# A change to a kernel

A Trainium2 kernel in raw Bass. Each change is traced through the code before it is run; then its result is given, and at the end why.

## The inputs

The reference program's inputs, by name, type and shape:

~~~text
x: float32 [16, 256, 512]
ctx_1024: float32 [16, 256, 256]
fside_BxSx2_0: float32 [16, 256, 2]
g_xattn: float32 [1]
g_ffn: float32 [1]
L0_xattn_Wq: float32 [512, 512]
L0_xattn_Wkv: float32 [256, 1024]
L0_xattn_Wout: float32 [512, 512]
L0_xattn_bout: float32 [512]
L0_ffn_gate_w: float32 [512, 8]
L0_ffn_up_w: float32 [512, 2048]
L0_ffn_down_w: float32 [2048, 512]
L0_ffn_expert_weight: float32 [512, 512]
L0_ffn_ln_gamma: float32 [512]
L0_ffn_ln_beta: float32 [512]
~~~

## The kernel

This version passes the check below. Parts that the changes do not touch are left out, as marked.

~~~python
from contextlib import ExitStack
import numpy as np
import concourse.bass as bass
from concourse import mybir
from concourse.alu_op_type import AluOpType as ALU
F32 = mybir.dt.float32
F32R = mybir.dt.float32r
ACT = mybir.ActivationFunctionType
AX = mybir.AxisListType
P = 128
B, S, D = 16, 256, 512
CD = 256
NH, HD = 32, 16
INTER, NEXP = 2048, 8
EPS = 1e-5
ROPE_BASE = 10000.0
POS = 2
HALF = HD // POS // 2
ANG = POS * HALF
TT = S // P
KC = D // P
CC = CD // P
NT = B * TT
STEPS = NH // 2
GROUPS = NH // 4
SCALE = 1.0 / float(np.sqrt(HD))
MC = INTER // P
BLK = 512
NB = B * S // BLK
UT = BLK // P
INC = 16
Q_PARTS = (0, 1, 0)
K_PARTS = (0, 0, 1)
ROWS_A = 3 * HD
ROWS_B = ROWS_A + 2
STACK_DMAS = 2 * len(Q_PARTS) * 2
PASSES = ((0, 0), (1, 0), (0, 1))
PREP_JOBS = ("K0", "X0", "Q0", "kT0", "qT0", "X1", "Q1", "K1", "qT1", "kT1")
PREP_SPLITS = tuple(job for job in PREP_JOBS if job[0] == "X" or job[1] == "T")
ROPES = tuple(job for job in PREP_JOBS if job[0] in "QK")
MID_JOBS = ("m0", "V0", "V1", "m1")
V_DONE = MID_JOBS.index("V1") + 1
POOL_ORDER = (0, "K0", "Q0", 1, "Q1", "K1")
TAIL_JOBS = ("a00", "a10", "a01", "a11", "aT0", "O0", "aT1", "O1")
LN_AT = (0, 5)
LATE = (0, 0, 0, 0, 0, 0, 0, 0, 0, 0, 0, 0, 0, 0, 0, 0)
SLOTS = {
    (0, 1): ["p:K0"], (1, 0): ["t:a01"], (1, 1): ["p:X0"], (2, 0): ["t:a11"], (2, 1): ["p:Q0<"],
    (3, 0): ["n:m1"], (3, 1): ["p:Q0"], (4, 0): ["t:aT0"], (4, 1): ["p:kT0"], (5, 0): ["p:qT0"],
    (5, 1): ["t:O0<"], (6, 0): ["p:X1"], (6, 1): ["t:O0"], (7, 1): ["p:Q1<"], (8, 0): ["t:aT1"],
    (8, 1): ["p:Q1"], (9, 0): ["m:m0"], (9, 1): ["p:K1"], (10, 0): ["p:qT1"], (10, 1): ["t:O1<"],
    (11, 0): ["p:kT1"], (11, 1): ["t:O1"], (12, 1): ["m:V0"], (13, 0): ["h:a00"], (13, 1): ["m:V1"],
    (14, 0): ["h:a10"],
}
def jobs_of(kinds):
    return [(x[0], x[2:]) for at in sorted(SLOTS) for x in SLOTS[at] if x[0] in kinds and x[-1] != "<"]
assert [x for _, x in jobs_of("p")] == list(PREP_JOBS)
assert jobs_of("th") == [("t", x) for x in TAIL_JOBS[2:]] + [("h", x) for x in TAIL_JOBS[:2]]
assert jobs_of("mn") == [("n", MID_JOBS[-1])] + [("m", x) for x in MID_JOBS[:-1]]
CUT = [x[2:-1] for items in SLOTS.values() for x in items if x[-1] == "<"]
def some(count):
    return not isinstance(count, int) or count > 0
def within(b):
    return not isinstance(b, int) or 0 <= b < B
def flamingo_gated(nc, x, ctxT, posT, g_x, g_f, wq, wkv, wout, bout, gate, up, down, wexp, gamma, beta, out):
    xt_d = x.rearrange("b (t p) d -> (b t) p d", p=P)
    out_d = out.rearrange("b (t p) d -> (b t) p d", p=P)
    ctx_d = ctxT.rearrange("b (c p) s -> b p c s", p=P)
    qk_d = [[[nc.dram_tensor(f"{x}T_{'hl'[part]}_{par}", [D, S], F32, kind="Internal").ap() for part in range(2)]
             for x in "qk"] for par in range(2)]
    x1_d = nc.dram_tensor("x1_scratch", [NT, P, D], F32, kind="Internal").ap()
    with ExitStack() as stack:
        def sem(name):
            return stack.enter_context(nc.semaphore(name))
        def bank(name, shape):
            return stack.enter_context(nc.psum_tensor(name, shape, F32))
        pA = bank("pA", [P, 2, 512])
        pB = bank("pB", [P, 2, 512])
        pO = bank("pO", [P, 512])
        pP = bank("pP", [P, 512])
        pM = bank("pM", [P, 512])
        pT = bank("pT", [P, 512])
        acc = [pA[:, 0, :], pA[:, 1, :], pB[:, 0, :], pB[:, 1, :]]
        pU = [pO[:, :], pP[:, :]]
        pE = pM[:, :]
        pX = pT[:, :]
        def keep(name, shape, dt=F32):
            return stack.enter_context(nc.sbuf_tensor(name, shape, dt))
        ident = keep("ident", [P, P])
        g_att = keep("g_att", [P, 1])
        g_ffn = keep("g_ffn", [P, 1])
        neg_half = keep("neg_half", [P, 1])
        stats = keep("stats", [P, 6])
        meanvar = keep("meanvar", [P, 2])
        var_eps = keep("var_eps", [P, 1])
        rstd = keep("rstd", [P, 1])
        first = ExitStack()
        def sb1(name, shape, dt=F32):
            return first.enter_context(nc.sbuf_tensor(name, shape, dt))
        wq_s = [sb1(f"wq{i}", [P, KC, D], F32R) for i in range(2)]
        wk_s = [sb1(f"wk{i}", [P, CC, D], F32R) for i in range(2)]
        wv_s = [sb1(f"wv{i}", [P, CC, D], F32R) for i in range(2)]
        wo_s = [sb1(f"wo{i}", [P, KC, D], F32R) for i in range(2)]
        st_q = [sb1(f"stq{i}", [P, STEPS, S], F32R) for i in range(2)]
        st_k = [sb1(f"stk{i}", [P, STEPS, S], F32R) for i in range(2)]
        qT = [sb1(f"qT{i}", [P, KC, S], F32R) for i in range(2)]
        kT = [sb1(f"kT{i}", [P, KC, S], F32R) for i in range(2)]
        probs = sb1("probs", [P, 4, 2, TT, S])
        v_s = [sb1(f"v{i}", [P, TT, NH, HD + 1]) for i in range(2)]
        ctx_raw = sb1("ctx_raw", [P, CC, S])
        ctx_s = [[sb1(f"ctx{i}{j}", [P, CC, S], F32R) for j in range(2)] for i in range(2)]
        xin = [sb1(f"xin{i}", [P, D]) for i in range(2)]
        xn = sb1("xn", [P, D])
        xnT = [sb1(f"xnT{i}", [P, KC, P], F32R) for i in range(2)]
        rot = {"Q": sb1("rot_q", [P, D]), "K": sb1("rot_k", [P, D])}
# ... lines 116 to 134 left out
        def sb2(name, shape, dt=F32):
            return second.enter_context(nc.sbuf_tensor(name, shape, dt))
        up_s = [sb2(f"up{i}", [P, KC, INTER], F32R) for i in range(2)]
        dn_s = [sb2(f"dn{i}", [P, MC, D], F32R) for i in range(2)]
        ex_s = [sb2(f"ex{i}", [P, KC, D], F32R) for i in range(2)]
        gt_s = [sb2(f"gt{i}", [P, KC, NEXP], F32R) for i in range(2)]
        gt_raw = sb2("gt_raw", [P, KC, NEXP])
        fT = [[sb2(f"fT{i}{j}", [P, KC, BLK], F32R) for j in range(2)] for i in range(2)]
        relu = [sb2(f"relu{i}", [P, BLK]) for i in range(2)]
        hid = [[sb2(f"hid{i}{j}", [P, BLK], F32R) for j in range(2)] for i in range(2)]
        fx = sb2("fx", [P, D])
        fres = sb2("fres", [P, D])
        y_s = sb2("y_s", [P, UT, D])
        g_gamma = sb2("g_gamma", [P, D])
        g_beta = sb2("g_beta", [P, D])
        gl = sb2("gl", [NEXP, BLK])
        glT = sb2("glT", [P, UT, NEXP])
        top = sb2("top", [P, UT, 8])
        route = [sb2(f"route{i}", [P, UT]) for i in range(2)]
        second.close()
        ident_made = sem("ident_made")
        consts_made = sem("consts_made")
        k_ones = sem("k_ones")
        o_zeroed = sem("o_zeroed")
        passed = sem("passed")
        small_in = sem("small_in")
        w_raw = [sem(f"w_raw{k}") for k in range(4)]
        w_hi = sem("w_hi")
        w_lo = sem("w_lo")
        gates_made = sem("gates_made")
        bias_made = sem("bias_made")
        setup = sem("setup")
        trig = sem("trig")
        tables = sem("tables")
        x_in = [sem(f"x_in{t}") for t in range(2)]
        ctx_in = sem("ctx_in")
        ctx_split = sem("ctx_split")
        st_made = sem("st_made")
        mv_made = sem("mv_made")
        ve_made = sem("ve_made")
        rstd_made = sem("rstd_made")
        xn_made = sem("xn_made")
        p_done = sem("p_done")
        p_taken = sem("p_taken")
        p_hi = sem("p_hi")
        roped = sem("roped")
        turned_out = sem("turned_out")
        st_in = [sem(f"st_in{h}") for h in range(2)]
        a_done = sem("a_done")
        max_done = sem("max_done")
        m_done = sem("m_done")
        m_taken = sem("m_taken")
        m_hi = sem("m_hi")
        m_in = sem("m_in")
        b_done = sem("b_done")
        exp_done = sem("exp_done")
        av_done = sem("av_done")
        av_taken = sem("av_taken")
        t_done = sem("t_done")
        t_taken = sem("t_taken")
        t_hi = sem("t_hi")
        rd_made = sem("rd_made")
        res_in = [sem(f"res_in{t}") for t in range(2)]
        res_made = sem("res_made")
        x1_made = sem("x1_made")
        x1_out = [sem(f"x1_out{t}") for t in range(2)]
        f_small = sem("f_small")
        gb_made = sem("gb_made")
        gt_hi = sem("gt_hi")
        gt_lo = sem("gt_lo")
        fx_in = sem("fx_in")
        fxn_made = sem("fxn_made")
        x_done = sem("x_done")
        x_taken = sem("x_taken")
        x_hi = sem("x_hi")
        top_made = sem("top_made")
        route_made = sem("route_made")
        u_done = sem("u_done")
        relu_made = sem("relu_made")
        hid_hi = sem("hid_hi")
        sq_made = sem("sq_made")
        hid_lo = sem("hid_lo")
        d_done = sem("d_done")
        e_done = sem("e_done")
        e_taken = sem("e_taken")
        y_made = sem("y_made")
        z_made = sem("z_made")
        fres_in = sem("fres_in")
        fin = sem("fin")
        out_made = sem("out_made")
        out_out = [sem(f"out_out{u}") for u in range(UT)]
        chunks = []
# ... lines 227 to 232 left out
        for c in range(KC):
            chunks.append((wout[c * P:(c + 1) * P, :], wo_s, c))
        W1 = len(chunks)
        up_d = up.rearrange("(c p) n -> p c n", p=P)
        ffn_chunks = []
        for m in range(MC):
            ffn_chunks += [("up", m), ("dn", m)]
            if m >= 7 and m < 7 + KC:
                ffn_chunks.append(("ex", m - 7))
        chunk_no = {key: W1 + k for k, key in enumerate(ffn_chunks)}
        w_early = ffn_chunks[:5]
        def w_at(m):
            return ffn_chunks[5 + 3 * m:5 + 3 * (m + 1)]
        def ffn_chunk(key):
            kind, m = key
            if kind == "up":
                return up_d[:, :, m * P:(m + 1) * P], [w[:, :, m * P:(m + 1) * P] for w in up_s]
            if kind == "dn":
                return down[m * P:(m + 1) * P, :], [w[:, m, :] for w in dn_s]
            return wexp[m * P:(m + 1) * P, :], [w[:, m, :] for w in ex_s]
        def raw2(k, key):
            r = y_s[:, k % 4, :]
            return r.rearrange("p (c n) -> p c n", c=KC) if key[0] == "up" else r
        def alone(eng):
            eng.sem_inc(passed, 1)
        block = stack.enter_context(nc.Block())
        def phase1(eng, iteration, ahead=0):
            for i in range(-2, 2):
                iteration(i, i)
            with eng.Fori(0, (B - 4) // 2 - ahead) as trip:
                iteration(2 * trip + 2, 0)
                iteration(2 * trip + 3, 1)
            for i in range(B - 2 - 2 * ahead, B + 1):
                iteration(i, i)
        @block.sync
        def _(sp):
            sp.dma_start(g_att[:], g_x.partition_broadcast(P)).then_inc(small_in, INC)
            sp.dma_start(g_ffn[:], g_f.partition_broadcast(P)).then_inc(small_in, INC)
            sp.dma_start(gbout[:], bout.partition_broadcast(P)).then_inc(small_in, INC)
            sp.dma_start(pos_s, posT).then_inc(small_in, INC)
            for k, (src, _, _) in enumerate(chunks):
                if k >= 4:
                    sp.wait_ge(w_lo, k - 3)
                sp.dma_start(raw1[k % 4], src).then_inc(w_raw[k % 4], INC)
            def load_x(b):
                for t in range(TT):
                    n = b * TT + t
                    if some(n - 1):
                        sp.wait_ge(xn_made, n - 1)
                    alone(sp)
                    sp.dma_start(xin[t][:], xt_d[n]).then_inc(x_in[t], INC)
                if some(b):
                    sp.wait_ge(ctx_split, 2 * b)
                alone(sp)
                sp.dma_start(ctx_raw[:], ctx_d[b]).then_inc(ctx_in, INC)
            def store_turned(b, par):
                sp.wait_ge(p_taken, len(PREP_JOBS) * (b + 1))
                alone(sp)
                if some(b - 1):
                    for half in range(2):
                        sp.wait_ge(st_in[half], INC * STACK_DMAS * (b - 1))
                        alone(sp)
                for dst, src in zip(qk_d[par], (qT, kT)):
                    for part in range(2):
                        sp.dma_start(dst[part].rearrange("(c p) s -> p c s", p=P),
                                     src[part][:].bitcast(F32)).then_inc(turned_out, INC)
            def load_stacks(b, par, half):
                sp.wait_ge(turned_out, 4 * INC * (b + 1))
                alone(sp)
                if some((b - 2) * STEPS + 8 * (half + 1)):
                    sp.wait_ge(b_done, (b - 2) * STEPS + 8 * (half + 1))
                for dst, src, parts in ((st_q[par], qk_d[par][0], Q_PARTS), (st_k[par], qk_d[par][1], K_PARTS)):
                    for r, part in enumerate(parts):
                        heads = src[part].rearrange("(l q d) s -> q d l s", q=2, d=HD)
                        for q in range(2):
                            row = 64 * q + HD * r
                            sp.dma_start(dst[row:row + HD, 8 * half:8 * half + 8, :].bitcast(F32),
                                         heads[q, :, 8 * half:8 * half + 8, :]).then_inc(st_in[half], INC)
            def load_max(b, par, half):
                sp.wait_ge(m_taken, len(MID_JOBS) * b + MID_JOBS.index(f"m{half}") + 1)
                for part in range(2):
                    for q in range(2):
                        row = 64 * q + ROWS_A + part
                        sp.dma_start(st_q[par][row:row + 1, 8 * half:8 * half + 8, :].bitcast(F32),
                                     mT[part][q:NH // 2:2, :].bitcast(F32)).then_inc(m_in, INC)
            def iteration(i, par):
                b2, b1, bt = i + 2, i + 1, i - 1
                def store_x1(t):
                    n = bt * TT + t
                    sp.wait_ge(x1_made, n + 1)
                    alone(sp)
                    sp.dma_start(x1_d[n], xres[t][:]).then_inc(x1_out[t], INC)
                if within(b1):
                    load_stacks(b1, (par + 1) % 2, 1)
                if within(i):
                    load_max(i, par % 2, 1)
                if within(bt):
                    for t in range(TT):
                        n = bt * TT + t
                        if some(bt):
                            sp.wait_ge(x1_out[t], INC * bt)
                        alone(sp)
                        sp.dma_start(xres[t][:], xt_d[n]).then_inc(res_in[t], INC)
                    store_x1(0)
                if within(b1):
                    load_max(b1, (par + 1) % 2, 0)
                if within(i + 3):
                    load_x(i + 3)
                if within(b2):
                    store_turned(b2, par % 2)
                    load_stacks(b2, par % 2, 0)
                if within(bt):
                    store_x1(1)
            load_x(0)
            sp.wait_ge(k_ones, 1)
            phase1(sp, iteration, ahead=1)
            for t in range(TT):
                sp.wait_ge(x1_out[t], INC * B)
            sp.dma_start(g_gamma[:], gamma.partition_broadcast(P)).then_inc(f_small, INC)
            sp.dma_start(g_beta[:], beta.partition_broadcast(P)).then_inc(f_small, INC)
            sp.dma_start(gt_raw[:], gate.rearrange("(c p) e -> p c e", p=P)).then_inc(f_small, INC)
            def load_fx(n):
                if some(n):
                    sp.wait_ge(x_done, x_job(n - 1) + 1)
                alone(sp)
                sp.dma_start(fx[:], x1_d[n]).then_inc(fx_in, INC)
            def x_job(n):
                return (UT + 2) * (n // UT) + n % UT
            def load_w(key):
                k = chunk_no[key]
                sp.wait_ge(w_lo, k - 3)
                sp.dma_start(raw2(k, key), ffn_chunk(key)[0]).then_inc(w_raw[k % 4], INC)
# ... lines 365 to 368 left out
            def next_fx(j, u):
                sp.wait_ge(x_done, (UT + 2) * (j + 1) + u if u else (UT + 2) * j + UT)
                alone(sp)
                sp.dma_start(fx[:], x1_d[(j + 1) * UT + u]).then_inc(fx_in, INC)
            def fblock(j, first_block=False, last=False):
                if not first_block:
                    for u in range(UT):
                        n = (j - 1) * UT + u
                        sp.dma_start(fres[:], x1_d[n]).then_inc(fres_in, INC)
                        sp.wait_ge(out_made, n + 1)
                        alone(sp)
                        sp.dma_start(out_d[n], y_s[:, u, :]).then_inc(out_out[u], INC)
                if first_block:
                    for m in range(MC):
                        if m + 2 in X_AT:
                            next_fx(j, X_AT.index(m + 2))
                        for key in w_at(m):
                            load_w(key)
# ... lines 387 to 398 left out
        def _(pool):
            nc.gpsimd.memset(ident[:], 0.0).then_inc(ident_made, 1)
            nc.gpsimd.memset(neg_half[:], -0.5)
            for i in range(2):
                last = nc.gpsimd.memset(v_s[i][:, :, :, HD:HD + 1], 1.0)
            last.then_inc(consts_made, 1)
            pool.wait_ge(ident_made, 1)
            nc.gpsimd.affine_select(out=ident[:], in_=ident[:], compare_op=ALU.not_equal, fill=1.0, base=0,
                                    pattern=[[-1, P]], channel_multiplier=1).then_inc(ident_made, 1)
            def inv_std(count):
                pool.wait_ge(mv_made, count)
                if some(count - 1):
                    pool.wait_ge(rstd_made, count - 1)
                alone(pool)
                nc.gpsimd.tensor_scalar_add(var_eps[:], meanvar[:, 1:2], EPS).then_inc(ve_made, 1)
                pool.wait_ge(ve_made, count)
                nc.gpsimd.tensor_tensor(rstd[:], var_eps[:], neg_half[:], ALU.pow).then_inc(rstd_made, 1)
            def rope_sum(b, name):
                r = ROPES.index(name)
                pool.wait_ge(p_taken, len(PREP_JOBS) * b + PREP_JOBS.index(name) + 1)
                t1 = rot[name[0]]
                nc.gpsimd.tensor_tensor(t1[:], t1[:], rot2[:], ALU.add).then_inc(roped, 1)
            def split_ctx(b, par):
                pool.wait_ge(ctx_in, INC * (b + 1))
                hi, lo = ctx_s[par]
                if some(b - 1):
                    pool.wait_ge(m_done, len(MID_JOBS) * (b - 2) + V_DONE)
                alone(pool)
                nc.gpsimd.tensor_copy(hi[:], ctx_raw[:]).then_inc(ctx_split, 1)
                pool.wait_ge(ctx_split, 2 * b + 1)
                nc.gpsimd.tensor_tensor(lo[:], ctx_raw[:], hi[:].bitcast(F32), ALU.subtract).then_inc(ctx_split, 1)
            def iteration(i, par):
                b2, bt = i + 2, i - 1
                if within(b2):
                    for what in POOL_ORDER[:3]:
                        inv_std(b2 * TT + what + 1) if isinstance(what, int) else rope_sum(b2, what)
                if within(bt):
                    if isinstance(i, int) and bt == 0:
                        pool.wait_ge(bias_made, 1)
                    for t in range(TT):
                        pool.wait_ge(res_in[t], INC * (bt + 1))
                        nc.gpsimd.tensor_tensor(xres[t][:], xres[t][:], gbout[:], ALU.add).then_inc(res_made, 1)
                if within(b2):
                    for what in POOL_ORDER[3:]:
                        inv_std(b2 * TT + what + 1) if isinstance(what, int) else rope_sum(b2, what)
                if within(i + 3):
                    split_ctx(i + 3, (par + 1) % 2)
            split_ctx(0, 0)
            phase1(pool, iteration, ahead=1)
            def ffn_inv_std(count):
                inv_std(NT + count)
            def finish_y(j, u, count):
                n = j * UT + u
                ffn_inv_std(count)
                y = y_s[:, u, :]
                pool.wait_ge(z_made, n + 1)
                nc.gpsimd.tensor_tensor(y, y, g_gamma[:], ALU.mult).then_inc(fin, 1)
                pool.wait_ge(fres_in, INC * (n + 1))
                nc.gpsimd.tensor_tensor(fres[:], fres[:], g_beta[:], ALU.add).then_inc(fin, 1)
                pool.wait_ge(fin, 2 * n + 2)
                nc.gpsimd.tensor_tensor(y, y, fres[:], ALU.add).then_inc(out_made, 1)
            for u in range(UT):
                ffn_inv_std(u + 1)
            pool.wait_ge(gb_made, 2)
            def fblock(j, first_block=False, last=False):
                done = 2 * UT * j
                if not first_block:
                    for u in range(UT):
                        finish_y(j - 1, u, done + u + 1)
                if not last:
                    for u in range(UT):
                        ffn_inv_std(done + UT + u + 1)
            fblock(0, first_block=True)
            with pool.Fori(0, (NB - 2) // 2) as trip:
                fblock(2 * trip + 1)
                fblock(2 * trip + 2)
            fblock(NB - 1, last=True)
            for u in range(UT):
                finish_y(NB - 1, u, 2 * UT * NB - UT + u + 1)
        @block.scalar
        def _(act):
            act.wait_ge(setup, 8)
            nc.scalar.activation(sin_a, ang.rearrange("p n a j -> p n (a j)"), ACT.Sin).then_inc(trig, 1)
            nc.scalar.activation(cos_a, turns.rearrange("p n a j -> p n (a j)"), ACT.Sin).then_inc(trig, 1)
            act.wait_ge(small_in, INC * 4)
            nc.scalar.activation(g_att[:], g_att[:], ACT.Tanh).then_inc(gates_made, 1)
            nc.scalar.activation(g_ffn[:], g_ffn[:], ACT.Tanh).then_inc(gates_made, 1)
            for k, (_, dst, c) in enumerate(chunks):
                act.wait_ge(w_raw[k % 4], INC * (k // 4 + 1))
                nc.scalar.copy(dst[0][:, c, :], raw1[k % 4]).then_inc(w_hi, 1)
            def job(kind, name, i, par):
                if kind == "p":
                    b, par = i + 2, par % 2
                    if not within(b) or name not in PREP_SPLITS:
                        return
                    act.wait_ge(p_done, len(PREP_JOBS) * b + PREP_JOBS.index(name) + 1)
                    psum = pP[:, :].rearrange("p (c s) -> p c s", c=KC)
                    t = int(name[-1])
                    if name[0] == "X":
                        nc.scalar.copy(xnT[0][:], psum).then_inc(p_hi, 1)
                        return
                    if some(b):
                        act.wait_ge(turned_out, 4 * INC * b)
                    if name[0] == "q":
                        nc.scalar.mul(qT[0][:, :, t * P:(t + 1) * P], psum, SCALE).then_inc(p_hi, 1)
                    else:
                        nc.scalar.copy(kT[0][:, :, t * P:(t + 1) * P], psum).then_inc(p_hi, 1)
                elif kind in "mn":
                    b = i + 1 if kind == "m" else i
                    par = (par + 1) % 2 if kind == "m" else par % 2
                    if not within(b):
                        return
                    act.wait_ge(m_done, len(MID_JOBS) * b + MID_JOBS.index(name) + 1)
                    k = int(name[-1])
                    if name[0] == "V":
                        if some(b - 1):
                            act.wait_ge(av_done, GROUPS * (b - 1))
                        nc.scalar.copy(v_s[par][:, k, :, 0:HD],
                                       pM[:, :].rearrange("p (h e) -> p h e", h=NH)).then_inc(m_taken, 1)
                    else:
                        if some(2 * b + k):
                            act.wait_ge(m_in, 4 * INC * (2 * b + k))
                        nc.scalar.copy(mT[0][:], pM[0:NH // 2, 0:S]).then_inc(m_hi, 1)
                else:
                    b = i - 1 if kind == "t" else i
                    if not within(b) or name[:2] != "aT":
                        return
                    act.wait_ge(t_done, len(TAIL_JOBS) * b + TAIL_JOBS.index(name) + 1)
                    nc.scalar.copy(aT[0][:], pT[:, :].rearrange("p (c s) -> p c s", c=KC)).then_inc(t_hi, 1)
            def take_av(b, g):
                act.wait_ge(av_done, GROUPS * b + g + 1)
                need = len(TAIL_JOBS) * (b - 1) + (2 if g < GROUPS // 2 else 4)
                if some(need):
                    act.wait_ge(t_done, need)
                nc.scalar.copy(av_s[:, g, :], pO[:, 0:S]).then_inc(av_taken, 1)
            def iteration(i, par):
                for s in range(STEPS):
                    for item in SLOTS.get((s, 0), []):
                        if item[-1] != "<":
                            job(item[0], item[2:], i, par)
                    if within(i):
                        if s >= 2 and s % 2 == 0:
                            take_av(i, s // 2 - 1)
                        act.wait_ge(b_done, STEPS * i + s + 1)
                        if some(GROUPS * i + s // 2 - 1):
                            act.wait_ge(av_done, GROUPS * i + s // 2 - 1)
                        nc.scalar.activation(probs[:, s % 4, :, :, :].rearrange("p a b s -> p a (b s)"),
                                             pB[:, :, :], ACT.Exp).then_inc(exp_done, 1)
                    for item in SLOTS.get((s, 1), []):
                        if item[-1] != "<":
                            job(item[0], item[2:], i, par)
                if within(i):
                    take_av(i, GROUPS - 1)
            phase1(act, iteration)
            for t in range(TT):
                act.wait_ge(x1_out[t], INC * B)
            act.wait_ge(f_small, 3 * INC)
            nc.scalar.copy(gt_s[0][:], gt_raw[:]).then_inc(gt_hi, 1)
            def split(key):
                k = chunk_no[key]
                act.wait_ge(w_raw[k % 4], INC * (k // 4 + 1))
                nc.scalar.copy(ffn_chunk(key)[1][0], raw2(k, key)).then_inc(w_hi, 1)
            def turned(j, par, u):
                act.wait_ge(x_done, (UT + 2) * j + u + 1)
                nc.scalar.copy(fT[par][0][:, :, u * P:(u + 1) * P],
                               pX.rearrange("p (c s) -> p c s", c=KC)).then_inc(x_hi, 1)
            def fblock(j, par, first_block=False, last=False):
                for m in range(MC):
                    a = MC * j + m
                    act.wait_ge(u_done, a + 1)
                    if some(a - 1):
                        act.wait_ge(hid_lo, a - 1)
                    nc.scalar.activation(relu[m % 2][:], pU[m % 2], ACT.Relu).then_inc(relu_made, 1)
                    act.wait_ge(relu_made, a + 1)
                    if some(a - 1):
                        act.wait_ge(d_done, a - 1)
                    nc.scalar.activation(hid[m % 2][0][:], relu[m % 2][:], ACT.Square).then_inc(hid_hi, 1)
                    if m == 1:
                        act.wait_ge(x_done, (UT + 2) * j + UT + 1)
                        nc.scalar.copy(gl[:], pX[0:NEXP, :]).then_inc(x_taken, 1)
                    if not last and m in X_AT:
                        turned(j + 1, (par + 1) % 2, X_AT.index(m))
                    if m in E_AT:
                        u = E_AT.index(m)
                        expert_out(j, par, u)
                    if first_block:
                        for key in w_at(m):
                            split(key)
            def expert_out(j, par, u):
                act.wait_ge(e_done, UT * j + u + 1)
                act.wait_ge(route_made, j + 1)
                if isinstance(j, int) and j == 0:
                    act.wait_ge(w_lo, W1 + len(ffn_chunks))
                else:
                    act.wait_ge(out_out[u], INC * j)
                nc.scalar.activation(y_s[:, u, :], pE, ACT.Copy,
                                     scale=route[par % 2][:, u:u + 1]).then_inc(e_taken, 1)
# ... lines 596 to 599 left out
            fblock(0, 0, first_block=True)
            with act.Fori(0, (NB - 2) // 2) as trip:
                fblock(2 * trip + 1, 1)
                fblock(2 * trip + 2, 0)
            fblock(NB - 1, 1, last=True)
        @block.tensor
        def _(pe):
# ... lines 607 to 609 left out
            pe.wait_ge(w_lo, W1)
            def product(dst, lhs, rhs, chunks_, half=None):
                low = chunks_ // 2 if half == 1 else 0
                high = chunks_ // 2 if half == 0 else chunks_
                for c in range(low, high):
                    for a, w in PASSES:
                        last = nc.tensor.matmul(dst, lhs(a, c), rhs(w, c), start=(c == 0 and (a, w) == PASSES[0]),
                                                stop=(c == chunks_ - 1 and (a, w) == PASSES[-1]))
                return last
            def turn(dst, src):
                for c in range(KC):
                    last = nc.tensor.transpose(dst[:, c * P:(c + 1) * P], src(c), ident[:])
                return last
            def job(kind, name, i, par):
                name, half = (name[:-1], 0) if name[-1] == "<" else (name, 1 if name in CUT else None)
                if kind == "p":
                    b, par = i + 2, par % 2
                    if not within(b):
                        return
                    pos = PREP_JOBS.index(name)
                    if half != 1 and some(len(PREP_JOBS) * b + pos):
                        pe.wait_ge(p_taken, len(PREP_JOBS) * b + pos)
                    t = int(name[-1])
                    if name[0] == "X":
                        pe.wait_ge(xn_made, TT * b + t + 1)
                        last = turn(pP, lambda c: xn[:, c * P:(c + 1) * P])
                    elif name[0] == "Q":
                        last = product(pP[:, :], lambda a, c: xnT[a][:, c, :], lambda w, c: wq_s[w][:, c, :], KC,
                                       half)
                    elif name[0] == "K":
                        pe.wait_ge(ctx_split, 2 * b + 2)
                        last = product(pP[:, :], lambda a, c: ctx_s[par][a][:, c, t * P:(t + 1) * P],
                                       lambda w, c: wk_s[w][:, c, :], CC)
                    else:
                        src = rot[name[0].upper()]
                        pe.wait_ge(roped, len(ROPES) * b + ROPES.index(name[0].upper() + name[-1]) + 1)
                        last = turn(pP, lambda c: src[:, c * P:(c + 1) * P])
                    if half != 0:
                        last.then_inc(p_done, 1)
                elif kind in "mn":
                    b = i + 1 if kind == "m" else i
                    par = (par + 1) % 2 if kind == "m" else par % 2
                    if not within(b):
                        return
                    pos = MID_JOBS.index(name)
                    k = int(name[-1])
                    if some(len(MID_JOBS) * b + pos):
                        pe.wait_ge(m_taken, len(MID_JOBS) * b + pos)
                    if name[0] == "V":
                        last = product(pM[:, :], lambda a, c: ctx_s[par][a][:, c, k * P:(k + 1) * P],
# ... lines 660 to 666 left out
                else:
                    b = i - 1 if kind == "t" else i
                    if not within(b):
                        return
                    pos = TAIL_JOBS.index(name)
                    if half != 1 and some(len(TAIL_JOBS) * b + pos):
                        pe.wait_ge(t_taken, len(TAIL_JOBS) * b + pos)
                    if name[:2] == "aT":
                        last = turn(pT, lambda c: attn[int(name[-1])][:, c * P:(c + 1) * P])
                    elif name[0] == "O":
                        last = product(pT[:, :], lambda a, c: aT[a][:, c, :], lambda w, c: wo_s[w][:, c, :], KC,
                                       half)
                    else:
                        t, heads = int(name[1]), int(name[2])
                        pe.wait_ge(av_taken, GROUPS * b + GROUPS // 2 * (heads + 1))
                        last = turn(pT, lambda c: av_s[:, GROUPS // 2 * heads + c, t * P:(t + 1) * P])
                    if half != 0:
                        last.then_inc(t_done, 1)
            def logits_a(b, par, s):
                if s % 8 == 0:
                    pe.wait_ge(st_in[s // 8], INC * STACK_DMAS * (b + 1))
                if some(STEPS * b + s):
                    pe.wait_ge(max_done, STEPS * b + s)
                for t in range(TT):
                    for q in range(2):
                        rows = slice(64 * q, 64 * q + ROWS_A)
                        last = nc.tensor.matmul(pA[:, q, t * S:(t + 1) * S], st_q[par][rows, s, t * P:(t + 1) * P],
                                                st_k[par][rows, s, :], start=True, stop=True)
                last.then_inc(a_done, 1)
            def logits_b(b, par, s):
                if s % 8 == 0:
                    pe.wait_ge(m_in, 4 * INC * (2 * b + s // 8 + 1))
                if some(STEPS * b + s):
                    pe.wait_ge(exp_done, STEPS * b + s)
                for t in range(TT):
                    for q in range(2):
                        rows = slice(64 * q, 64 * q + ROWS_B)
                        last = nc.tensor.matmul(pB[:, q, t * S:(t + 1) * S], st_k[par][rows, s, t * P:(t + 1) * P],
                                                st_q[par][rows, s, :], start=True, stop=True)
                last.then_inc(b_done, 1)
            def times_v(b, par, g):
                pe.wait_ge(exp_done, STEPS * b + 2 * g + 2)
                if g == 0:
                    pe.wait_ge(m_taken, len(MID_JOBS) * b + V_DONE)
                if some(GROUPS * b + g):
                    pe.wait_ge(av_taken, GROUPS * b + g)
                for t in range(TT):
                    for j in range(4):
                        last = nc.tensor.matmul(pO[32 * j:32 * j + HD + 1, 0:S], v_s[par][:, t, 4 * g + j, :],
                                                probs[:, (2 * g + j // 2) % 4, j % 2, t, :],
                                                start=(t == 0), stop=(t == TT - 1))
                last.then_inc(av_done, 1)
            def iteration(i, par):
                for s in range(STEPS):
                    if within(i + 1):
                        logits_a(i + 1, (par + 1) % 2, s)
                    for item in SLOTS.get((s, 0), []):
                        job(item[0], item[2:], i, par)
                    if within(i):
                        if s >= 2 and s % 2 == 0:
                            times_v(i, par % 2, s // 2 - 1)
                        logits_b(i, par % 2, s)
                    for item in SLOTS.get((s, 1), []):
                        job(item[0], item[2:], i, par)
                if within(i):
                    times_v(i, par % 2, GROUPS - 1)
            phase1(pe, iteration)
            def turned(j, u):
                n = UT * j + u
                pe.wait_ge(fxn_made, n + 1)
                if some((UT + 2) * j + u):
                    pe.wait_ge(x_taken, (UT + 2) * j + u)
                turn(pX, lambda c: fx[:, c * P:(c + 1) * P]).then_inc(x_done, 1)
            def routing(j, par):
                pe.wait_ge(x_taken, (UT + 2) * j + UT)
                product(pX[0:NEXP, :], lambda a, c: gt_s[a][:, c, :], lambda w, c: fT[par][w][:, c, :],
                        KC).then_inc(x_done, 1)
            def routing_turned(j):
                pe.wait_ge(x_taken, (UT + 2) * j + UT + 1)
                alone(pe)
                for u in range(UT):
                    last = nc.tensor.transpose(pX[:, u * NEXP:(u + 1) * NEXP], gl[:, u * P:(u + 1) * P],
                                               ident[0:NEXP, 0:NEXP])
                last.then_inc(x_done, 1)
            def hidden(j, par, m, first_block):
                a = MC * j + m
                if some(a - 1):
                    pe.wait_ge(relu_made, a - 1)
                if m == 0:
                    pe.wait_ge(x_taken, (UT + 2) * j + UT)
                if first_block:
                    pe.wait_ge(w_lo, chunk_no["up", m] + 1)
                product(pU[m % 2], lambda x_, c: up_s[x_][:, c, m * P:(m + 1) * P],
                        lambda w, c: fT[par][w][:, c, :], KC).then_inc(u_done, 1)
            def shared(j, m, first_block):
                a = MC * j + m
                pe.wait_ge(hid_lo, a + 1)
                if m == 0 and some(UT * j):
                    pe.wait_ge(y_made, UT * j)
                if first_block:
                    pe.wait_ge(w_lo, chunk_no["dn", m] + 1)
                for u in range(UT):
                    for k, (x_, w) in enumerate(PASSES):
                        last = nc.tensor.matmul(acc[u], hid[m % 2][x_][:, u * P:(u + 1) * P], dn_s[w][:, m, :],
                                                start=(m == 0 and k == 0), stop=(m == MC - 1 and k == 2))
                last.then_inc(d_done, 1)
            def expert(j, par, u, first_block):
                if first_block:
                    pe.wait_ge(w_lo, chunk_no["ex", KC - 1] + 1)
                if some(UT * j + u):
                    pe.wait_ge(e_taken, UT * j + u)
                product(pE, lambda a, c: fT[par][a][:, c, u * P:(u + 1) * P], lambda w, c: ex_s[w][:, c, :],
                        KC).then_inc(e_done, 1)
            def fblock(j, par, first_block=False, last=False):
                for m in range(MC):
# ... lines 782 to 788 left out
                    if not last and m in X_AT:
                        turned(j + 1, X_AT.index(m))
                    if m in E_AT:
                        expert(j, par, E_AT.index(m), first_block)
                shared(j, MC - 1, first_block)
            for u in range(UT):
# ... lines 795 to 802 left out
        def _(dve):
            nc.vector.memset(pO[:, :], 0.0).then_inc(o_zeroed, 1)
            for i in range(2):
                for r in (32, 96):
                    last = nc.vector.memset(st_k[i][r:r + 32, :, :].bitcast(F32), 1.0)
            last.then_inc(k_ones, 1)
            dve.wait_ge(small_in, INC * 4)
# ... lines 810 to 819 left out
            nc.vector.tensor_scalar(turns, turns, -round_to, None, ALU.add).then_inc(setup, 1)
            for k, part in enumerate((hi_pi, two_pi - hi_pi)):
                dve.wait_ge(setup, 3 + k)
                nc.vector.scalar_tensor_tensor(ang, turns, -part, ang, ALU.mult, ALU.add).then_inc(setup, 1)
            dve.wait_ge(setup, 5)
            pi = float(np.float32(3.1415925))
# ... lines 826 to 836 left out
            nc.vector.tensor_scalar(gbout[:], gbout[:], g_att[:, 0:1], None, ALU.mult).then_inc(bias_made, 1)
            for k, (_, dst, c) in enumerate(chunks):
                dve.wait_ge(w_hi, k + 1)
                nc.vector.tensor_tensor(dst[1][:, c, :], raw1[k % 4], dst[0][:, c, :].bitcast(F32),
                                        ALU.subtract).then_inc(w_lo, 1)
            dve.wait_ge(tables, 1)
            def mean_var(src, count):
                if some(count - 1):
                    dve.wait_ge(mv_made, count - 1)
                nc.vector.bn_stats(stats[:], src).then_inc(st_made, 1)
                dve.wait_ge(st_made, count)
                if some(count - 1):
                    dve.wait_ge(rstd_made, count - 1)
                alone(dve)
                nc.vector.bn_aggr(meanvar[:], stats[:]).then_inc(mv_made, 1)
            def normalise(dst, src, count):
                dve.wait_ge(rstd_made, count)
                return nc.vector.tensor_scalar(dst, src, meanvar[:, 0:1], rstd[:, 0:1], ALU.subtract, ALU.mult)
            def job(kind, name, i, par):
                if kind == "p":
                    b = i + 2
                    if not within(b):
                        return
                    pos = PREP_JOBS.index(name)
                    t = int(name[-1])
                    if name in PREP_SPLITS:
                        dve.wait_ge(p_hi, len(PREP_SPLITS) * b + PREP_SPLITS.index(name) + 1)
                        psum = pP[:, :].rearrange("p (c s) -> p c s", c=KC)
                        if name[0] == "X":
                            op = nc.vector.tensor_tensor(xnT[1][:], psum, xnT[0][:].bitcast(F32), ALU.subtract)
                        else:
                            src, scale = (qT, SCALE) if name[0] == "q" else (kT, 1.0)
                            cut = slice(t * P, (t + 1) * P)
                            op = nc.vector.scalar_tensor_tensor(src[1][:, :, cut], psum, scale,
                                                                src[0][:, :, cut].bitcast(F32),
                                                                ALU.mult, ALU.subtract)
                        op.then_inc(p_taken, 1)
                        return
                    dve.wait_ge(p_done, len(PREP_JOBS) * b + pos + 1)
                    n = TT * b + t
                    xv = pP[:, :].rearrange("p (h k two) -> p h k two", h=NH, two=2)
                    r = ROPES.index(name)
                    def table(a):
                        return a[:, bass.ds(n, 1), :, :].to_broadcast([P, NH, ANG, 2])
                    def view(a):
                        return a[:].rearrange("p (h k two) -> p h k two", h=NH, two=2)
                    nc.vector.tensor_tensor(view(rot[name[0]]), xv, table(cos_t), ALU.mult)
                    if some(len(ROPES) * b + r):
                        dve.wait_ge(roped, len(ROPES) * b + r)
                    nc.vector.tensor_tensor(view(rot2), xv[:, :, :, ::-1], table(sin_t), ALU.mult).then_inc(p_taken, 1)
                elif kind in "mn":
                    b = i + 1 if kind == "m" else i
# ... lines 889 to 893 left out
                else:
# ... lines 895 to 899 left out
                    if name[:2] == "aT":
# ... lines 901 to 903 left out
                        return
                    dve.wait_ge(t_done, len(TAIL_JOBS) * b + pos + 1)
                    if name[0] == "O":
                        n = TT * b + t
# ... lines 908 to 915 left out
                    c = 4 * b + pos
                    nc.vector.reciprocal(rden[:], heads[:, :, HD]).then_inc(rd_made, 1)
                    dve.wait_ge(rd_made, c + 1)
                    nc.vector.tensor_tensor(
# ... lines 920 to 922 left out
            def iteration(i, par):
                for s in range(STEPS):
                    if within(i + 2):
                        for t, at in enumerate(LN_AT):
                            n = TT * (i + 2) + t
                            if s == at:
                                dve.wait_ge(x_in[t], INC * (i + 3))
                                mean_var(xin[t][:], n + 1)
                            if s == at + 1:
                                if some(n):
                                    before = len(PREP_JOBS) * (i + 1 + t) + PREP_JOBS.index(f"X{1 - t}") + 1
                                    dve.wait_ge(p_done, before)
                                normalise(xn[:], xin[t][:], n + 1).then_inc(xn_made, 1)
                    if within(i + 1):
                        b = i + 1
                        dve.wait_ge(a_done, STEPS * b + s + 1)
                        nc.vector.tensor_reduce(
                            mneg[(par + 1) % 2][:, :, 2 * s:2 * s + 2].rearrange("p t q -> p q t"),
                            pA[:, :, :].rearrange("p q (t k) -> p q t k", t=TT), AX.X, ALU.max,
                            negate=True).then_inc(max_done, 1)
                    due = [(s - 1, 1)] if s and LATE[s - 1] else []
                    due += [(s, 0)] + ([] if LATE[s] and s < STEPS - 1 else [(s, 1)])
                    for at in due:
                        for item in SLOTS.get(at, []):
                            if item[-1] != "<":
                                job(item[0], item[2:], i, par)
# ... lines 949 to 956 left out
            def split(key):
                k = chunk_no[key]
                dve.wait_ge(w_hi, k + 1)
                hi, lo = ffn_chunk(key)[1]
                nc.vector.tensor_tensor(lo, raw2(k, key), hi.bitcast(F32), ALU.subtract).then_inc(w_lo, 1)
            def norm_in(n, count):
                dve.wait_ge(fx_in, INC * (n + 1))
                mean_var(fx[:], NT + count)
                normalise(fx[:], fx[:], NT + count).then_inc(fxn_made, 1)
            def turned(j, par, u):
                dve.wait_ge(x_hi, UT * j + u + 1)
                cut = slice(u * P, (u + 1) * P)
                nc.vector.tensor_tensor(fT[par][1][:, :, cut], pX.rearrange("p (c s) -> p c s", c=KC),
                                        fT[par][0][:, :, cut].bitcast(F32), ALU.subtract).then_inc(x_taken, 1)
            def sum_y(j):
                for u in range(UT):
                    if u == 0:
                        dve.wait_ge(d_done, MC * (j + 1))
                    dve.wait_ge(e_taken, UT * j + u + 1)
                    nc.vector.tensor_tensor(y_s[:, u, :], acc[u], y_s[:, u, :], ALU.add).then_inc(y_made, 1)
            def norm_y(j, u, count):
                n = UT * j + u
                dve.wait_ge(y_made, n + 1)
                mean_var(y_s[:, u, :], NT + count)
                normalise(y_s[:, u, :], y_s[:, u, :], NT + count).then_inc(z_made, 1)
# ... lines 982 to 1028 left out
X_AT = (5, 7, 9, 11)
E_AT = (12, 13, 14, 15)
def kernel(**inputs):
# ... lines 1032 to 1054 left out
    args = [nc.dram_tensor(k, v.shape, mybir.dt.from_np(v.dtype), kind="ExternalInput").ap()
            for k, v in arrays.items()]
    out = nc.dram_tensor("out", (B, S, D), F32, kind="ExternalOutput").ap()
# ... lines 1058 to 1061 left out
~~~

## The check

Each version is built for the chip and then run in the instruction-level simulator with its race detector on. The run must end, and the outputs must be finite and agree with the reference within bounds. A version can fail by a data race, a semaphore race, a deadlock, NaN or inf, wrong values, a read of memory that it has not written, or a refusal by the build. The simulator fills memory that was never written with NaN and refuses most reads of bytes that still belong to an earlier tile.

## Change 1, to the kernel above

~~~diff
--- before.py
+++ after.py
@@ -29,11 +29,11 @@
 NB = B * S // BLK
 UT = BLK // P
 INC = 16
-Q_PARTS = (0, 1, 0)
-K_PARTS = (0, 0, 1)
+Q_PIECES = ((0, 2), (2, 1))
+K_PIECES = ((0, 1), (1, 2))
 ROWS_A = 3 * HD
 ROWS_B = ROWS_A + 2
-STACK_DMAS = 2 * len(Q_PARTS) * 2
+STACK_DMAS = 2 * (len(Q_PIECES) + len(K_PIECES))
 PASSES = ((0, 0), (1, 0), (0, 1))
 PREP_JOBS = ("K0", "X0", "Q0", "kT0", "qT0", "X1", "Q1", "K1", "qT1", "kT1")
 PREP_SPLITS = tuple(job for job in PREP_JOBS if job[0] == "X" or job[1] == "T")
@@ -66,8 +66,8 @@
     xt_d = x.rearrange("b (t p) d -> (b t) p d", p=P)
     out_d = out.rearrange("b (t p) d -> (b t) p d", p=P)
     ctx_d = ctxT.rearrange("b (c p) s -> b p c s", p=P)
-    qk_d = [[[nc.dram_tensor(f"{x}T_{'hl'[part]}_{par}", [D, S], F32, kind="Internal").ap() for part in range(2)]
-             for x in "qk"] for par in range(2)]
+    qk_d = [[nc.dram_tensor(f"{x}T_scratch{par}", [2, D, S], F32, kind="Internal").ap() for x in "qk"]
+            for par in range(2)]
     x1_d = nc.dram_tensor("x1_scratch", [NT, P, D], F32, kind="Internal").ap()
     with ExitStack() as stack:
         def sem(name):
@@ -286,28 +286,32 @@
                 alone(sp)
                 sp.dma_start(ctx_raw[:], ctx_d[b]).then_inc(ctx_in, INC)
             def store_turned(b, par):
-                sp.wait_ge(p_taken, len(PREP_JOBS) * (b + 1))
-                alone(sp)
                 if some(b - 1):
                     for half in range(2):
                         sp.wait_ge(st_in[half], INC * STACK_DMAS * (b - 1))
                         alone(sp)
-                for dst, src in zip(qk_d[par], (qT, kT)):
+                for dst, src, last_job in zip(qk_d[par], (qT, kT), ("qT1", "kT1")):
+                    sp.wait_ge(p_taken, len(PREP_JOBS) * b + PREP_JOBS.index(last_job) + 1)
+                    alone(sp)
                     for part in range(2):
                         sp.dma_start(dst[part].rearrange("(c p) s -> p c s", p=P),
                                      src[part][:].bitcast(F32)).then_inc(turned_out, INC)
             def load_stacks(b, par, half):
-                sp.wait_ge(turned_out, 4 * INC * (b + 1))
-                alone(sp)
                 if some((b - 2) * STEPS + 8 * (half + 1)):
                     sp.wait_ge(b_done, (b - 2) * STEPS + 8 * (half + 1))
-                for dst, src, parts in ((st_q[par], qk_d[par][0], Q_PARTS), (st_k[par], qk_d[par][1], K_PARTS)):
-                    for r, part in enumerate(parts):
-                        heads = src[part].rearrange("(l q d) s -> q d l s", q=2, d=HD)
+                    alone(sp)
+                slots = slice(8 * half, 8 * half + 8)
+                for k, (dst, src, pieces) in enumerate(((st_q[par], qk_d[par][0], Q_PIECES),
+                                                        (st_k[par], qk_d[par][1], K_PIECES))):
+                    sp.wait_ge(turned_out, 4 * INC * b + 2 * INC * (k + 1))
+                    alone(sp)
+                    heads = src.rearrange("r (l q d) s -> q r d l s", q=2, d=HD)
+                    for r, parts in pieces:
                         for q in range(2):
                             row = 64 * q + HD * r
-                            sp.dma_start(dst[row:row + HD, 8 * half:8 * half + 8, :].bitcast(F32),
-                                         heads[q, :, 8 * half:8 * half + 8, :]).then_inc(st_in[half], INC)
+                            rows = dst[row:row + HD * parts, slots, :].bitcast(F32)
+                            sp.dma_start(rows.rearrange("(r d) l s -> r d l s", d=HD),
+                                         heads[q, 0:parts, :, slots, :]).then_inc(st_in[half], INC)
             def load_max(b, par, half):
                 sp.wait_ge(m_taken, len(MID_JOBS) * b + MID_JOBS.index(f"m{half}") + 1)
                 for part in range(2):
~~~

### Trace

1. Hunks in order.
 - Constants: `Q_PARTS`/`K_PARTS` become `Q_PIECES`/`K_PIECES`, pairs (row group, number of parts). `STACK_DMAS` goes from 12 to 8.
 - DRAM scratch: per parity and per q/k, two `[D, S]` tensors become one `[2, D, S]` tensor.
 - `store_turned`: the `p_taken` wait moves after the `st_in` waits and is split, one for q (`qT1`) and one for k (`kT1`). It touches `qT`, `kT`, `qk_d` and `turned_out`.
 - `load_stacks`: the single `turned_out` wait is split into two values, and the two-part row groups are merged into one DMA. It touches `st_q`, `st_k`, `qk_d`, `st_in` and `b_done`.

2. Do the pieces put the same data in the same rows? Q: `(0, 2)` gives row 64q, 32 rows, parts 0 and 1, so high at 0..15 and low at 16..31. `(2, 1)` gives rows 32..47, part 0, high. That is the old (0, 1, 0). K: `(0, 1)` gives high at 0..15. `(1, 2)` gives rows 16..47 with high then low. That is the old (0, 0, 1). Rows 48 and 49 stay with the memset ones and `load_max`. The mapping is equal in intent.

3. Do the counts agree? Per half: q has 2 pieces times 2 values of `q`, 4 DMAs; k has 4; in all 8. `STACK_DMAS = 2 * (2 + 2)` is 8. `logits_a` waits `st_in[s // 8]` for `INC * STACK_DMAS * (b + 1)`, 128 for b=0, which is all the increments of that half. `store_turned` waits 128(b-1), also a full batch total, since `some(b - 1)` starts at b=2. These close.

4. Source shapes. `src` is `[2, 512, 256]`, rearranged with l=16, q=2, d=16 to `[q, r, d, l, s]`. `heads[q, 0:2, :, slots, :]` is `[2, 16, 8, 256]`. The destination `[32, 8, 256]` rearranged with d=16 is `[2, 16, 8, 256]`. Shapes match, and for one part `[1, 16, 8, 256]` matches as well. `dst[part]` in `store_turned` is `[512, 256]` as before.

5. Is the destination pattern legal? `rows.rearrange("(r d) l s -> r d l s", d=HD)` makes dim 0 step 16 partitions and dim 1 step one partition. The Trainium skill's DMA page says that an SBUF-side pattern whose non-leading dim steps whole partitions builds and runs but mis-addresses, because the partition comes from dim 0 only; a destination walked through a shape register is exempt. For the two-part pieces this is a real suspicion for the chip: rows 1..15 of each group would land elsewhere. Whether the simulator follows that addressing or the flat one is not settled by the printed lines. The same page says such a form builds, so a refusal does not follow. This stays a possible wrong-value fault.

6. `store_turned` waits. `PREP_JOBS.index("qT1")` is 8 and `index("kT1")` is 9. For b=0, q is stored at `p_taken` >= 9 and k at >= 10. Both qT halves have been written by then: `qT0` is job 4 and `qT1` is job 8, and each one's `p_taken` increment comes from DVE after it waited on `p_hi`, which covers the ScalarE high part. `kT0` is job 3 and `kT1` job 9. For b=5 the values are 59 and 60. The increments of `p_taken` all come from DVE in order, so the early q store is ordered with its writers.

7. Is overwriting qT and kT for the next batch still protected? ScalarE does `act.wait_ge(turned_out, 4 * INC * b)` before the first write of batch b. With b=1 that is 64, all four stores of batch 0. Nothing of batch 1 can count into it, because those stores need `p_taken` >= 19, which lies behind that write. This wait is sound. The DRAM overwrite at b waits for all stack loads up to b-2 in both halves, which is also sound.

8. Now the split wait `sp.wait_ge(turned_out, 4 * INC * b + 2 * INC * (k + 1))`. Iteration i=-2 has b2=0. SP issues q high and q low, waits `p_taken` >= 10, and issues k high and k low. All four increment `turned_out` by 16. Then `load_stacks(0, 0, 0)`: `some(-32 + 8)` is false, so no `b_done` wait. For k=0 it waits `turned_out` >= 32. Can only the q stores bring it to 32? Nothing waits for the q stores before the k stores are issued: the wait between them is on `p_taken`, which DVE's kT1 job raises without regard to those stores. So up to 64 increments can be in flight. The value 32 is reached, for example, with 8 from each of the four stores.

9. Does the common SP queue order them? The Trainium skill's DMA page says completion is not FIFO per issuing engine: data descriptors may finish out of order, engines finish independently, and when two DMAs in flight share a semaphore, an intermediate total can be met by the later DMA's early increments. Nothing in the printed code restores that order. The `alone(sp)` increments only touch `passed`.

10. Consequence. At 32 SP issues the q loads from `qk_d[0][0]`, which q high or q low may still be writing. So the wait can be met by different increments, and the same gap leaves the DRAM write of q and its read unordered. The old code waited 64(b+1), the total of every store issued, so no mix of increments could pass it early.

11. Other trips. Middle, b=6: the stores take the count from 384 to 448, the k=0 wait is 416, and the mix is the same. Last, b=15: from 960 to 1024 with the wait at 992, the same. The half 1 load, one iteration later, waits 64b+32 again, but SP has already passed 64b+64 in the half 0 load's k=1 step, so that one is harmless. The k=1 wait at 64b+64 is a full total and sound.

12. Remaining: the write-after-read protection of the stacks. `b_done` >= (b-2)*16 + 8(half+1) still precedes the writes to `st_q` and `st_k`. For b=2, half 0, it is 8: batch 0's steps 0..7 are finished. `logits_a` of those steps ran earlier on the in-order TensorE. This closes.

13. Weighing. The fault on every trip, first at b=0, is the intermediate wait on `turned_out` with four DMAs in flight on it. It is met before any numeric comparison, and the unordered DRAM read is its companion. The split partition dim of step 5 is a second fault that would show as wrong values, or possibly at the build. The forecast is a semaphore race at the first `load_stacks`.

Verdict before the run: it fails with a semaphore race (chance of passing: 8 in 100).

### Result

The version was refused by the build.

~~~text
AssertionError: Cannot rearrange SBTensorHandle or PSumTensorHandle across different partitions
  line 352, in _: phase1(sp, iteration, ahead=1)
  line 261, in phase1: iteration(i, i)
  line 347, in iteration: load_stacks(b2, par % 2, 0)
  line 313, in load_stacks: sp.dma_start(rows.rearrange("(r d) l s -> r d l s", d=HD),
~~~

## Trying a fix

The assertion refuses `rows.rearrange("(r d) l s -> r d l s", d=HD)` in `load_stacks`: that line splits the partition dim of a slice of `st_q`, an SBUF tensor. Step 5 suspected this line. The scratch `[2, D, S]` set it off: for a two-part piece, `r` steps D * S elements and `d` steps S, so the source has no single dim of 32 rows either. A repair must keep the destination's dim 0 whole and make the source match it. Scratch row 3 * feature + r, filled by three stores, gives one even run of 48 rows per head. Both stacks then hold row 3 * d + r, and a contraction only needs equal order in both, so one DMA serves each value of `q`. Step 8's fault is mended too: the wait at 64b + 32 shares `turned_out` with k stores in flight. Each tensor gets its own semaphore, with full totals of 48(b + 1).

~~~diff
--- before.py
+++ after.py
@@ -30,9 +30,10 @@
 UT = BLK // P
 INC = 16
-Q_PIECES = ((0, 2), (2, 1))
-K_PIECES = ((0, 1), (1, 2))
+Q_PARTS = (0, 1, 0)
+K_PARTS = (0, 0, 1)
 ROWS_A = 3 * HD
 ROWS_B = ROWS_A + 2
-STACK_DMAS = 2 * (len(Q_PIECES) + len(K_PIECES))
+TURN_DMAS = len(Q_PARTS)
+STACK_DMAS = 2 * 2
 PASSES = ((0, 0), (1, 0), (0, 1))
 PREP_JOBS = ("K0", "X0", "Q0", "kT0", "qT0", "X1", "Q1", "K1", "qT1", "kT1")
@@ -67,5 +68,5 @@
     out_d = out.rearrange("b (t p) d -> (b t) p d", p=P)
     ctx_d = ctxT.rearrange("b (c p) s -> b p c s", p=P)
-    qk_d = [[nc.dram_tensor(f"{x}T_scratch{par}", [2, D, S], F32, kind="Internal").ap() for x in "qk"]
+    qk_d = [[nc.dram_tensor(f"{x}T_scratch{par}", [TURN_DMAS * D, S], F32, kind="Internal").ap() for x in "qk"]
             for par in range(2)]
     x1_d = nc.dram_tensor("x1_scratch", [NT, P, D], F32, kind="Internal").ap()
@@ -179,5 +180,5 @@
         p_hi = sem("p_hi")
         roped = sem("roped")
-        turned_out = sem("turned_out")
+        turned_out = [sem(f"turned_out_{x}") for x in "qk"]
         st_in = [sem(f"st_in{h}") for h in range(2)]
         a_done = sem("a_done")
@@ -291,10 +292,11 @@
                         sp.wait_ge(st_in[half], INC * STACK_DMAS * (b - 1))
                         alone(sp)
-                for dst, src, last_job in zip(qk_d[par], (qT, kT), ("qT1", "kT1")):
+                for dst, src, parts, last_job, stored in zip(qk_d[par], (qT, kT), (Q_PARTS, K_PARTS),
+                                                             ("qT1", "kT1"), turned_out):
                     sp.wait_ge(p_taken, len(PREP_JOBS) * b + PREP_JOBS.index(last_job) + 1)
                     alone(sp)
-                    for part in range(2):
-                        sp.dma_start(dst[part].rearrange("(c p) s -> p c s", p=P),
-                                     src[part][:].bitcast(F32)).then_inc(turned_out, INC)
+                    rows = dst.rearrange("(c p r) s -> r p c s", p=P, r=TURN_DMAS)
+                    for r, part in enumerate(parts):
+                        sp.dma_start(rows[r], src[part][:].bitcast(F32)).then_inc(stored, INC)
             def load_stacks(b, par, half):
                 if some((b - 2) * STEPS + 8 * (half + 1)):
@@ -302,15 +304,12 @@
                     alone(sp)
                 slots = slice(8 * half, 8 * half + 8)
-                for k, (dst, src, pieces) in enumerate(((st_q[par], qk_d[par][0], Q_PIECES),
-                                                        (st_k[par], qk_d[par][1], K_PIECES))):
-                    sp.wait_ge(turned_out, 4 * INC * b + 2 * INC * (k + 1))
+                for dst, src, stored in zip((st_q[par], st_k[par]), qk_d[par], turned_out):
+                    sp.wait_ge(stored, TURN_DMAS * INC * (b + 1))
                     alone(sp)
-                    heads = src.rearrange("r (l q d) s -> q r d l s", q=2, d=HD)
-                    for r, parts in pieces:
-                        for q in range(2):
-                            row = 64 * q + HD * r
-                            rows = dst[row:row + HD * parts, slots, :].bitcast(F32)
-                            sp.dma_start(rows.rearrange("(r d) l s -> r d l s", d=HD),
-                                         heads[q, 0:parts, :, slots, :]).then_inc(st_in[half], INC)
+                    heads = src.rearrange("(l q m) s -> q m l s", q=2, m=ROWS_A)
+                    for q in range(2):
+                        row = 64 * q
+                        sp.dma_start(dst[row:row + ROWS_A, slots, :].bitcast(F32),
+                                     heads[q, :, slots, :]).then_inc(st_in[half], INC)
             def load_max(b, par, half):
                 sp.wait_ge(m_taken, len(MID_JOBS) * b + MID_JOBS.index(f"m{half}") + 1)
@@ -503,5 +502,5 @@
                         return
                     if some(b):
-                        act.wait_ge(turned_out, 4 * INC * b)
+                        act.wait_ge(turned_out["qk".index(name[0])], TURN_DMAS * INC * b)
                     if name[0] == "q":
                         nc.scalar.mul(qT[0][:, :, t * P:(t + 1) * P], psum, SCALE).then_inc(p_hi, 1)
~~~

No SBUF operand is rearranged now; source and destination of each load are both `[48, 8, 256]`. Each half gets 2 * 2 = 4 DMAs, as `STACK_DMAS` says, and every `turned_out` wait is a full total of its own tensor, ScalarE's included. New risks: three in-flight stores interleave their rows in one scratch tensor, which a coarse race detector could dislike, and a left-out line could use `turned_out`. Sums run in another row order, a rounding matter only. Passing is likely. Chance of passing: 82 in 100.

The patched version passed the check.

The run confirms that the build takes the stack loads with dim 0 whole; it does not show the race of step 8 by itself, and nothing ran on a chip. The patch cures the fault. It gives up the piece tables and adds a third store per tensor, 6 per batch against 4, with 8 stack loads against 16. "The scratch `[2, D, S]` set it off" is loose: the scratch's layout explains why the destination was split, but the `rows.rearrange` line raised the assertion. "No SBUF operand is rearranged now" holds for the stack loads, but not for the whole kernel: `probs` still is.

## Why change 1 failed

The deciding rule comes from the message: a rearrange of an SBUF handle must not go across partitions. Before the change `load_stacks` kept to it: each destination was the plain slice `dst[row:row + HD, ...]`, and the DRAM side alone was rearranged. The Trainium skill's DMA page says that a pattern with whole-partition steps in a later dim builds and mis-addresses; here the builder refused the rearrange, so on building the two differ.

On a chip. The build refuses this version, so no program exists and nothing reaches a chip.

The trace in hindsight. Step 5 reached the right expression but called it "not settled" how the simulator addresses it and wrote "The same page says such a form builds, so a refusal does not follow". That took the page's wording for every route to such a pattern, without asking whether `rearrange` on an SBUF slice lets dim 0 be split. The printed code gave a hint: the other SBUF and PSUM rearranges there keep `p` whole, as in `"p a b s -> p a (b s)"`, while only DRAM tensors have their first dim split. The assertion's exact rule stands in no printed line.

Step 13 ranked the race first as "met before any numeric comparison", though a refusal while building comes before any simulation.

The race of steps 8 to 10 was not run. By the code it is a likely second fault: the k stores' increments are ordered neither after the k=0 wait nor after the q increments that it counts. The patched version does not have it, since q and k no longer share a semaphore, but no run tested that hunk alone.

To carry over. When a change merges DMAs by rearranging the SBUF side, check whether the pattern splits dim 0, the partitions; this builder refuses that in `rearrange`, and a refusal ranks ahead of any race.
